# A change to a kernel

A Trainium2 kernel in Tile for eight cores. Each change is traced through the code before it is run; then its result is given, and at the end why.

## The inputs

From the reference program:

~~~python
kernel_name = 'mk_seq_postln_d1_jaxref_r8_e2594e'
~~~

The reference program's inputs, by name, type and shape, before any split over the cores:

~~~text
L0_attn_x: bfloat16 [4, 512, 128]
L0_attn_Wkqv: bfloat16 [16, 128, 264]
L0_attn_bkqv: bfloat16 [16, 264]
L0_attn_Wp: bfloat16 [128, 128]
L0_attn_bp: bfloat16 [128]
L0_ffn_router_ln_scale: bfloat16 [128]
L0_ffn_router_ln_bias: bfloat16 [128]
L0_ffn_router_w: bfloat16 [8, 128]
L0_ffn_router_b: bfloat16 [8]
L0_ffn_expert_ln_scale: bfloat16 [8, 128]
L0_ffn_expert_ln_bias: bfloat16 [8, 128]
L0_ffn_w1: bfloat16 [8, 512, 128]
L0_ffn_b1: bfloat16 [8, 512]
L0_ffn_w2: bfloat16 [8, 128, 512]
L0_ffn_b2: bfloat16 [8, 128]
~~~

## The kernel

This version passes the check below. Lines that stand in the diff are not repeated here, as marked.

~~~python
# ... lines 1 to 5 stand in the diff
I32 = mybir.dt.int32
# ... lines 7 to 12 stand in the diff
NE = 8
HID = 512
# ... lines 15 to 23 stand in the diff
    nc.vector.tensor_scalar(y[:], seed[:], -1.0, float(0x5F3759DF), op0=ALU.mult, op1=ALU.add)
    cur = y[:].bitcast(F32)
    for it in range(iters):
        t = pool.tile([128, n], F32, name=f"rs_t{it}")
        nc.vector.tensor_tensor(t[:], cur, cur, ALU.mult)
        t2 = pool.tile([128, n], F32, name=f"rs_u{it}")
        nc.vector.scalar_tensor_tensor(t2[:], t[:], -0.5, v, op0=ALU.mult, op1=ALU.mult)
        if it == iters - 1:
            dst = out
        else:
            nt = pool.tile([128, n], F32, name=f"rs_n{it}")
            dst = nt[:]
# ... lines 36 to 341 stand in the diff
~~~

## The check

Each version is built for the chip and then run in the instruction-level simulator with its race detector on. The run must end, and the outputs must be finite and agree with the reference within bounds. A version can fail by a data race, a semaphore race, a deadlock, NaN or inf, wrong values, a read of memory that it has not written, or a refusal by the build. The simulator fills memory that was never written with NaN and refuses most reads of bytes that still belong to an earlier tile. Tile gives a tile its slot at its first write; tiles of one tag take their slots in the order in which the code first writes them, while other ready work may be reordered; a deadlock over slots is found when the kernel is built.

## Change 1, to the kernel above

~~~diff
--- before.py
+++ after.py
@@ -1,5 +1,5 @@
 import concourse.bass as bass
-import concourse.tile as tile
+from contextlib import ExitStack
 from concourse import mybir
 BF = mybir.dt.bfloat16
 F32 = mybir.dt.float32
@@ -7,6 +7,7 @@
 U32 = mybir.dt.uint32
 ALU = mybir.AluOpType
 AF = mybir.ActivationFunctionType
+ET = mybir.EngineType
 D = 128
 NH = 16
 DH = 8
@@ -15,9 +16,18 @@
 SCALE = 1.0 / (128.0 ** 0.5)
 E1 = 1e-5
 E2 = 1e-6
+GROUPS = [list(range(8))]
 def input_shard_spec():
-    return {"L0_attn_x": (("core_a", "core_b"), None, None)}
-def rsqrt_newton(nc, pool, out, v, n, iters=3):
+    ex = ("core_a", "core_b", "hbm")
+    return {
+        "L0_attn_x": (("core_a", "core_b"), None, None),
+        "L0_ffn_expert_ln_scale": (ex, None),
+        "L0_ffn_expert_ln_bias": (ex, None),
+        "L0_ffn_w1": (ex, None, None),
+        "L0_ffn_b1": (ex, None),
+        "L0_ffn_w2": (ex, None, None),
+    }
+def rsqrt_newton(nc, pool, out, v, n, iters=2):
     seed = pool.tile([128, n], I32, name="rs_seed")
     nc.vector.tensor_scalar(seed[:], v.bitcast(I32), 1, None, op0=ALU.logical_shift_right)
     y = pool.tile([128, n], I32, name="rs_y")
@@ -36,306 +46,536 @@
         nc.vector.scalar_tensor_tensor(dst, t2[:], 1.5, cur, op0=ALU.add, op1=ALU.mult)
         cur = dst
 def kernel(tc, ins, outs):
-    nc = tc.nc
-    x = ins["L0_attn_x"][0]
-    Wkqv = ins["L0_attn_Wkqv"]
-    out = outs[0]
-    P = ExitPools(tc)
-    with P as pools:
-        cst, wrk, ps_s, ps_q, ps_pv = pools
-        build(tc, nc, ins, x, Wkqv, out, cst, wrk, ps_s, ps_q, ps_pv)
-class ExitPools:
-    def __init__(self, tc):
-        from contextlib import ExitStack
-        self.tc = tc
-        self.st = ExitStack()
-    def __enter__(self):
-        tc, st = self.tc, self.st
-        st.__enter__()
-        cst = st.enter_context(tc.sbuf_pool(name="cst", bufs=1))
-        wrk = st.enter_context(tc.sbuf_pool(name="wrk", bufs=2))
-        ps_s = st.enter_context(tc.psum_pool(name="ps_s", bufs=2))
-        ps_q = st.enter_context(tc.psum_pool(name="ps_q", bufs=3))
-        ps_pv = st.enter_context(tc.psum_pool(name="ps_pv", bufs=1))
-        return cst, wrk, ps_s, ps_q, ps_pv
-    def __exit__(self, *a):
-        return self.st.__exit__(*a)
-def build(tc, nc, ins, x, Wkqv, out, cst, wrk, ps_s, ps_q, ps_pv):
-    rows = cst.tile([64, 128], BF, name="rows")
-    xT = cst.tile([128, 1, 512], BF, name="xT")
-    wkT = cst.tile([128, 2, 2048], BF, name="wkT")
-    w1T = [cst.tile([128, 1, 2048], BF, name=f"w1T{i}") for i in range(2)]
-    w2T = [cst.tile([128, 4, 512], BF, name=f"w2T{i}") for i in range(2)]
-    wv = cst.tile([128, NH, DH], BF, name="wv")
-    wp = cst.tile([128, 128], BF, name="wp")
-    bprow = cst.tile([1, 128], BF, name="bprow")
-    rbrow = cst.tile([1, NE], BF, name="rbrow")
-    b1row = cst.tile([1, NE * HID], BF, name="b1row")
-    b2row = cst.tile([1, NE * D], BF, name="b2row")
-    wflat = Wkqv.rearrange("h d e -> (h d) e")
-    nc.sync.dma_start_transpose(xT[:], x[:, :])
-    for a, b in ((0, 256), (256, 1024), (1024, 2048)):
-        nc.sync.dma_start_transpose(wkT[:, :, a:b], wflat[a:b, 0:256])
-    w1f = ins["L0_ffn_w1"].rearrange("e h d -> (e h) d")
-    w2f = ins["L0_ffn_w2"].rearrange("e d h -> (e d) h")
-    for i in range(2):
-        nc.sync.dma_start_transpose(w1T[i][:], w1f[2048 * i:2048 * (i + 1), :])
-        nc.sync.dma_start_transpose(w2T[i][:], w2f[512 * i:512 * (i + 1), :])
-    g = nc.gpsimd
-    a = nc.scalar
-    a.dma_start(rows[0:16, :], ins["L0_attn_bkqv"][:, 128:256])
-    a.dma_start(wv[:], Wkqv[:, :, 256:264].rearrange("h d e -> d h e"))
-    g.dma_start(rows[16:24, :], ins["L0_ffn_expert_ln_scale"][:, :])
-    g.dma_start(rows[24:32, :], ins["L0_ffn_expert_ln_bias"][:, :])
-    g.dma_start(rows[32:40, :], ins["L0_ffn_router_w"][:, :])
-    g.dma_start(rows[40:41, :], ins["L0_ffn_router_ln_scale"].rearrange("(a d) -> a d", a=1))
-    g.dma_start(rows[41:42, :], ins["L0_ffn_router_ln_bias"].rearrange("(a d) -> a d", a=1))
-    with nc.allow_non_contiguous_dma(reason="bv row"):
-        g.dma_start(rows[42:43, :].rearrange("a (h e) -> a h e", h=NH),
-                    ins["L0_attn_bkqv"][:, 256:264].rearrange("(a h) e -> a h e", a=1))
-    g.dma_start(wp[:], ins["L0_attn_Wp"][:, :])
-    g.dma_start(bprow[:], ins["L0_attn_bp"].rearrange("(a d) -> a d", a=1))
-    g.dma_start(rbrow[:], ins["L0_ffn_router_b"].rearrange("(a d) -> a d", a=1))
-    g.dma_start(b1row[:], ins["L0_ffn_b1"].rearrange("(a e) h -> a (e h)", a=1))
-    g.dma_start(b2row[:], ins["L0_ffn_b2"].rearrange("(a e) h -> a (e h)", a=1))
-    ident = cst.tile([128, 128], BF, name="ident")
-    ident32 = cst.tile([128, 128], F32, name="ident32")
-    zer = cst.tile([128, 128], F32, name="zer")
-    onesrow = cst.tile([1, 128], BF, name="onesrow")
-    onesrow32 = cst.tile([1, 128], F32, name="onesrow32")
-    mboth = cst.tile([128, 2, 64], BF, name="mboth")
-    mneg = cst.tile([128, 2, 64], BF, name="mneg")
-    iota8 = cst.tile([128, NE], F32, name="iota8")
-    vaug = cst.tile([128, 4, NH, 9], BF, name="vaug")
-    nc.gpsimd.memset(zer[:], 0.0)
-    nc.gpsimd.affine_select(ident32[:], zer[:], pattern=[[-1, 128]], compare_op=ALU.not_equal,
-                            fill=1.0, base=0, channel_multiplier=1)
-    nc.vector.tensor_copy(ident[:], ident32[:])
-    nc.gpsimd.affine_select(mboth[:], zer[:].rearrange("p (a b) -> p a b", a=2),
-                            pattern=[[1, 2], [2, 64]], compare_op=ALU.is_ge,
-                            fill=-30000.0, base=0, channel_multiplier=-1)
-    nc.gpsimd.iota(iota8[:], pattern=[[1, NE]], base=0, channel_multiplier=0,
-                   allow_small_or_imprecise_dtypes=True)
-    nc.vector.memset(onesrow[:], 1.0)
-    nc.vector.memset(onesrow32[:], 1.0)
-    nc.gpsimd.memset(vaug[:, :, :, 8:9], 1.0)
-    j = nc.vector.partition_id() % 2
-    nc.vector.tensor_copy(mneg[:], mboth[:, bass.ds(j, 1), :].to_broadcast([128, 2, 64]))
-    cps = ps_q.tile([128, 64], BF, name="cps", tag="q")
-    nc.tensor.transpose(cps[:, 0:43], rows[0:43, :], ident[0:43, 0:43])
-    colb = cst.tile([128, 43], BF, name="colb")
-    nc.vector.tensor_copy(colb[:], cps[:, 0:43])
-    colf = cst.tile([128, 43], F32, name="colf")
-    nc.vector.tensor_copy(colf[:], cps[:, 0:43])
-    bqT = colb[:, 0:16]
-    lsT = colf[:, 16:24]
-    lbT = colf[:, 24:32]
-    rwT = colf[:, 32:40]
-    rsc = colf[:, 40:41]
-    rbc = colf[:, 41:42]
-    rwS = cst.tile([128, NE], F32, name="rwS")
-    nc.vector.tensor_scalar(rwS[:], rwT, rsc, None, op0=ALU.mult)
-    bvb = cst.tile([128, 128], BF, name="bvb")
-    nc.gpsimd.tensor_copy(bvb[:], colb[:, 42:43].to_broadcast([128, 128]))
-    rcp = ps_q.tile([1, NE], F32, name="rcp", tag="q")
-    nc.tensor.matmul(rcp[:], lhsT=rbc, rhs=rwT, start=True, stop=True)
-    rconst = cst.tile([1, NE], F32, name="rconst")
-    nc.vector.tensor_tensor(rconst[:], rcp[:], rbrow[:], ALU.add)
-    xq = cst.tile([128, 256], BF, name="xq")
-    nc.vector.tensor_copy(xq[:], xT[:, 0, :].rearrange("p (i two) -> p i two", two=2)[:, :, bass.ds(j, 1)]
-                          .rearrange("p i o -> p (i o)"))
-    vps = ps_q.tile([128, 4, 128], F32, name="vps", tag="q")
-    for k in range(4):
-        nc.tensor.matmul(vps[:, k, :], lhsT=xT[:, 0, 128 * k:128 * (k + 1)],
-                         rhs=wv[:].rearrange("p h e -> p (h e)"), start=True, stop=True)
-    nc.scalar.copy(vaug[:, :, :, 0:8], vps[:].rearrange("p k (h e) -> p k h e", h=NH))
-    pv = ps_pv.tile([128, 2, NH, 9], F32, name="pv")
-    qT = [None] * 8
-    c_sb = {}
-    def make_q(pr):
-        mp = ps_q.tile([128, 2, 128], F32, name="mp", tag="q")
+    with ExitStack() as st:
+        Kernel(tc, ins, outs, st).run()
+class Kernel:
+    def __init__(self, tc, ins, outs, st):
+        self.tc, self.nc, self.ins, self.out = tc, tc.nc, ins, outs[0]
+        self.cst = st.enter_context(tc.sbuf_pool(name="cst", bufs=1))
+        self.wrk = st.enter_context(tc.sbuf_pool(name="wrk", bufs=2))
+        self.ps_s = st.enter_context(tc.psum_pool(name="ps_s", bufs=2))
+        self.ps_q = st.enter_context(tc.psum_pool(name="ps_q", bufs=3))
+        self.ps_pv = st.enter_context(tc.psum_pool(name="ps_pv", bufs=1))
+    def c(self, shape, dt, name):
+        return self.cst.tile(shape, dt, name=name)
+    def setup(self):
+        nc, c, ins = self.nc, self.c, self.ins
+        g, a, v = nc.gpsimd, nc.scalar, nc.vector
+        wflat = ins["L0_attn_Wkqv"].rearrange("h d e -> (h d) e")
+        self.xn = c([128, 4, 128], BF, "xn")
+        self.wkT = c([128, 2, 2048], BF, "wkT")
+        self.w1T = c([128, 1, HID], BF, "w1T")
+        self.w2T = c([128, 4, 128], BF, "w2T")
+        self.wv = c([128, NH, DH], BF, "wv")
+        self.wp = c([128, 128], BF, "wp")
+        self.rbb = c([128, NE], BF, "rbb")
+        self.rowsA = c([128, 128], BF, "rowsA")
+        self.rowsB = c([128, 128], BF, "rowsB")
+        self.bppad = c([128, 128], BF, "bppad")
+        self.b1pad = c([128, HID], BF, "b1pad")
+        self.b2pad = c([128, D], BF, "b2pad")
+        self.ident = c([128, 128], BF, "ident")
+        self.ident32 = c([128, 128], F32, "ident32")
+        self.zer = c([128, 128], F32, "zer")
+        self.warm = c([128, 128], BF, "warm")
+        self.eps1 = c([128, 1], F32, "eps1")
+        self.e0 = c([128, 128], BF, "e0")
+        self.e0s = c([128, 128], BF, "e0s")
+        self.cmat = c([128, 128], F32, "cmat")
+        self.iota8 = c([128, NE], F32, "iota8")
+        self.c01 = c([1, 2], F32, "c01")
+        self.vaug = c([128, 4, NH, 9], BF, "vaug")
+        self.xT = c([128, 514], BF, "xT")
+        self.gpad = [c([128, 128], BF, f"gpad{i}") for i in range(2)]
+        self.pA = [c([128, 2, 2, 256], BF, f"pA{i}") for i in range(2)]
+        self.pB = [c([128, 2, 512], BF, f"pB{i}") for i in range(3)]
+        v.memset(self.warm[:], 0.0)
+        v.memset(self.rowsA[:], 0.0)
+        v.memset(self.eps1[:], E1)
+        nc.sync.dma_start(self.xn[:], self.ins["L0_attn_x"][0].rearrange("(k p) d -> p k d", p=128))
+        a.dma_start(self.rowsA[0:16, :], ins["L0_attn_bkqv"][:, 128:256])
+        a.dma_start(self.wv[:], ins["L0_attn_Wkqv"][:, :, 256:264].rearrange("h d e -> d h e"))
+        wk = self.wkT
+        for h0, n in ((0, 2), (2, 6), (8, 8)):
+            nc.sync.dma_start_transpose(wk[:, :, 128 * h0:128 * (h0 + n)],
+                                        wflat[128 * h0:128 * (h0 + n), 0:256])
+        nc.sync.dma_start_transpose(self.w1T[:], ins["L0_ffn_w1"][0])
+        nc.sync.dma_start_transpose(self.w2T[:], ins["L0_ffn_w2"][0])
+        g.memset(self.zer[:], 0.0)
+        g.affine_select(self.ident32[:], self.zer[:], pattern=[[-1, 128]], compare_op=ALU.not_equal,
+                        fill=1.0, base=0, channel_multiplier=1)
+        v.tensor_copy(self.ident[:], self.ident32[:])
+        v.memset(self.xT[:], 0.0)
+        v.memset(self.vaug[:, :, :, 8:9], 1.0)
+        v.memset(self.c01[:, 0:1], 0.0)
+        v.memset(self.c01[:, 1:2], 1.0)
+        pid = v.partition_id()
+        self.j = pid % 2
+        self.joff = (7 - pid) % 2
+        v.tensor_copy(self.vaug[0:1, 0, :, 8:9],
+                      self.c01[:, bass.ds(self.j, 1)].rearrange("p (a b) -> p a b", a=1).to_broadcast([1, NH, 1]))
+        tiny = c([1, 2], F32, "tiny")
+        a.activation(tiny[:], self.c01[:], AF.Exp)
+        g.memset(self.b1pad[:], 0.0)
+        for t_ in (self.rowsB, self.bppad, self.b2pad, self.gpad[0], self.gpad[1]):
+            g.memset(t_[:], 0.0)
+        for t_ in self.pB:
+            g.memset(t_[:, :, 0:64], 0.0)
+        for t_ in self.pA:
+            g.memset(t_[:, :, :, 0:64], 0.0)
+        row = lambda n: ins[n].rearrange("(a d) -> a d", a=1)
+        g.dma_start(self.rowsB[0:1, :], ins["L0_ffn_expert_ln_scale"][:, :])
+        g.dma_start(self.rowsB[1:2, :], ins["L0_ffn_expert_ln_bias"][:, :])
+        g.dma_start(self.b1pad[0:1, :], ins["L0_ffn_b1"][:, :])
+        g.dma_start(self.rowsB[2:10, :], ins["L0_ffn_router_w"][:, :])
+        g.dma_start(self.rowsB[10:11, :], row("L0_ffn_router_ln_scale"))
+        g.dma_start(self.rowsB[11:12, :], row("L0_ffn_router_ln_bias"))
+        with nc.allow_non_contiguous_dma(reason="value bias as one row"):
+            g.dma_start(self.rowsB[12:13, :].rearrange("a (h e) -> a h e", h=NH),
+                        ins["L0_attn_bkqv"][:, 256:264].rearrange("(a h) e -> a h e", a=1))
+        sy = nc.sync
+        sy.dma_start(self.wp[:], ins["L0_attn_Wp"][:, :])
+        sy.dma_start(self.bppad[0:1, :], row("L0_attn_bp"))
+        sy.dma_start(self.rbb[:], row("L0_ffn_router_b").to_broadcast([128, NE]))
+        sy.dma_start(self.b2pad[0:NE, :], ins["L0_ffn_b2"][:, :])
+    def prep_x(self):
+        nc = self.nc
+        self.pvbank = self.ps_pv.tile([128, 512], F32, name="pvbank")
+        self.pv = self.pvbank[:, 0:288].rearrange("p (t h c) -> p t h c", t=2, h=NH)
+        self.cs = {h0: self.c([128, n], F32, f"cs{h0}") for h0, n in ((0, 2), (2, 6), (8, 8))}
+        self.cs_of = {}
+        self.busy(20)
+        xps = self.ps_s.tile([128, 4, 128], BF, name="xps", tag="s")
+        for k in range(4):
+            nc.tensor.transpose(xps[:, k, :], self.xn[:, k, :], self.ident[:])
+        nc.vector.tensor_copy(self.xT[:, bass.ds(self.joff, 512)], xps[:].rearrange("p k n -> p (k n)"))
+        rp = self.ps_q.tile([128, 128], BF, name="rpA", tag="q")
+        nc.tensor.transpose(rp[:], self.rowsA[:], self.ident[:])
+        self.bqT = self.c([128, 16], BF, "bqT")
+        nc.scalar.copy(self.bqT[:], rp[:, 0:16])
+    def busy(self, n):
+        for _ in range(n):
+            self.nc.tensor.matmul(self.pvbank[:, 384:512], lhsT=self.warm[:, 0:128], rhs=self.warm[:, 0:128],
+                                  start=True, stop=True, skip_group_check=True)
+    def xq(self, lo, hi):
+        return self.xT[:, 1 + 2 * lo:2 * hi:2]
+    def make_v(self):
+        nc = self.nc
+        vps = self.ps_q.tile([128, 4, 128], F32, name="vps", tag="q")
+        for k in range(4):
+            nc.tensor.matmul(vps[:, k, :], lhsT=self.xT[:, 128 * k:128 * (k + 1)],
+                             rhs=self.wv[:].rearrange("p h e -> p (h e)"), start=True, stop=True)
+        nc.vector.tensor_copy(self.vaug[:, :, :, 0:8], vps[:].rearrange("p k (h e) -> p k h e", h=NH))
+    def make_c(self, h0, n):
+        nc = self.nc
+        cp = self.ps_q.tile([128, 16], F32, name="cp", tag="q")
+        for i in range(n):
+            h = h0 + i
+            nc.tensor.matmul(cp[:, i:i + 1], lhsT=self.wkT[:, 0, 128 * h:128 * h + 128],
+                             rhs=self.bqT[:, h:h + 1], start=True, stop=True)
+        nc.vector.tensor_copy(self.cs[h0][:], cp[:, 0:n])
+        for i in range(n):
+            self.cs_of[h0 + i] = self.cs[h0][:, i:i + 1]
+    def m_mm(self, dst, h):
+        self.nc.tensor.matmul(dst, lhsT=self.wkT[:, 1, 128 * h:128 * h + 128],
+                              rhs=self.wkT[:, 0, 128 * h:128 * h + 128], start=True, stop=True)
+    def first_m(self):
+        nc = self.nc
+        self.m0 = [self.c([128, 128], BF, f"m0_{i}") for i in range(2)]
+        mp = [self.ps_q.tile([128, 128], F32, name=f"mp0{i}", tag="q") for i in range(2)]
         for i in range(2):
-            h = 2 * pr + i
-            nc.tensor.matmul(mp[:, i, :], lhsT=wkT[:, 1, 128 * h:128 * h + 128],
-                             rhs=wkT[:, 0, 128 * h:128 * h + 128], start=True, stop=True)
-        m_sb = wrk.tile([128, 2, 128], BF, name="m_sb")
-        nc.vector.tensor_copy(m_sb[:], mp[:])
-        cp = ps_q.tile([128, 2, 1], F32, name="cp", tag="q")
+            self.m_mm(mp[i][:], i)
+        nc.vector.tensor_copy(self.m0[0][:], mp[0][:])
+        nc.scalar.copy(self.m0[1][:], mp[1][:])
+    def first_q(self):
+        nc = self.nc
+        qp = [self.ps_q.tile([128, 256], F32, name=f"qp0{i}", tag="q") for i in range(2)]
+        q = [self.c([128, 256], BF, f"q0_{i}") for i in range(2)]
         for i in range(2):
-            h = 2 * pr + i
-            nc.tensor.matmul(cp[:, i, :], lhsT=wkT[:, 0, 128 * h:128 * h + 128],
-                             rhs=bqT[:, h:h + 1], start=True, stop=True)
-        cs = wrk.tile([128, 2, 1], F32, name="cs")
-        nc.vector.tensor_copy(cs[:], cp[:])
-        qp = ps_q.tile([128, 2, 256], F32, name="qp", tag="q")
+            nc.tensor.matmul(qp[i][:], lhsT=self.m0[i][:], rhs=self.xq(0, 256), start=True, stop=True)
+        nc.vector.tensor_scalar(q[0][:], qp[0][:], self.cs_of[0], None, op0=ALU.add)
+        nc.scalar.activation(q[1][:], qp[1][:], AF.Identity, bias=self.cs_of[1])
+        self.qT[0] = [q[0][:], q[1][:]]
+    def make_m(self, pr, act=False):
+        nc = self.nc
+        mp = self.ps_q.tile([128, 256], F32, name="mp", tag="q")
         for i in range(2):
-            nc.tensor.matmul(qp[:, i, :], lhsT=m_sb[:, i, :], rhs=xq[:], start=True, stop=True)
-        q = cst.tile([128, 2, 256], BF, name=f"q{pr}")
-        nc.vector.tensor_tensor(q[:], qp[:], cs[:].to_broadcast([128, 2, 256]), ALU.add)
-        qT[pr] = q
-    def mask_mm(sp_cols, stop=True):
-        nc.tensor.matmul(sp_cols, lhsT=ident[:], rhs=mneg[:], start=False, stop=stop)
-    def attn_A(quad):
-        sp = ps_s.tile([128, 2, 512], F32, name="sA", tag="s")
-        for bk in range(2):
-            pr = 2 * quad + bk
+            self.m_mm(mp[:, 128 * i:128 * i + 128], 2 * pr + i)
+        m = self.wrk.tile([128, 256], BF, name="m_sb")
+        if act:
+            nc.scalar.copy(m[:], mp[:])
+        else:
+            nc.vector.tensor_copy(m[:], mp[:])
+        self.m[pr] = m
+    def make_q(self, pr):
+        nc = self.nc
+        m = self.m[pr]
+        qp = self.ps_q.tile([128, 2, 256], F32, name="qp", tag="q")
+        for i in range(2):
+            nc.tensor.matmul(qp[:, i, :], lhsT=m[:, 128 * i:128 * i + 128], rhs=self.xq(0, 256), start=True, stop=True)
+        q = self.c([128, 2, 256], BF, f"q{pr}")
+        h0 = max(h for h in self.cs if h <= 2 * pr)
+        cs = self.cs[h0][:, 2 * pr - h0:2 * pr - h0 + 2].rearrange("p (a b) -> p a b", b=1)
+        nc.vector.tensor_tensor(q[:], qp[:], cs.to_broadcast([128, 2, 256]), ALU.add)
+        self.qT[pr] = [q[:, 0, :], q[:, 1, :]]
+    KB = (3, 2, 0, 1)
+    def scores(self, u):
+        nc = self.nc
+        kind, n = u
+        sp = self.ps_s.tile([128, 2, 512], F32, name="s" + kind, tag="s")
+        self.sp[u] = sp
+        xk = lambda k: self.xT[:, 128 * k:128 * k + 128]
+        if kind == "A":
+            for bk in range(2):
+                q = self.qT[2 * n + bk]
+                for i in range(2):
+                    o = 192 * i
+                    nc.tensor.matmul(sp[:, bk, o:o + 64], lhsT=xk(1), rhs=q[i][:, 64:128], start=True, stop=True)
+                    nc.tensor.matmul(sp[:, bk, o + 64:o + 192], lhsT=xk(0), rhs=q[i][:, 0:128], start=True, stop=True)
+        else:
+            q = self.qT[n]
             for i in range(2):
-                o = 192 * i
-                nc.tensor.matmul(sp[:, bk, o:o + 128], lhsT=xT[:, 0, 0:128], rhs=qT[pr][:, i, 0:128],
-                                 start=(i == 0), stop=False)
-                nc.tensor.matmul(sp[:, bk, o + 128:o + 192], lhsT=xT[:, 0, 128:256], rhs=qT[pr][:, i, 64:128],
-                                 start=False, stop=False)
-                mask_mm(sp[:, bk, o:o + 256].rearrange("p (r c) -> p r c", r=2)[:, :, 0:64], stop=(i == 1))
-        pA = wrk.tile([128, 2, 2, 192], BF, name="pA")
-        nc.scalar.activation(pA[:], sp[:, :, 0:384].rearrange("p b (i c) -> p b i c", i=2), AF.Exp, scale=SCALE)
-        for bk in range(2):
-            for i in range(2):
-                h = 4 * quad + 2 * bk + i
-                nc.tensor.matmul(pv[:, 0, h, :], lhsT=pA[:, bk, i, 0:128], rhs=vaug[:, 0, h, :],
-                                 start=True, stop=False, skip_group_check=True)
-                nc.tensor.matmul(pv[64:128, 0, h, :], lhsT=pA[:, bk, i, 128:192], rhs=vaug[:, 1, h, :],
-                                 start=False, stop=True, skip_group_check=True)
-    def attn_B(pr):
-        sp = ps_s.tile([128, 2, 512], F32, name="sB", tag="s")
-        for i in range(2):
-            for k in range(3):
-                nc.tensor.matmul(sp[:, i, 128 * k:128 * k + 128], lhsT=xT[:, 0, 128 * k:128 * k + 128],
-                                 rhs=qT[pr][:, i, 128:256], start=(k == 0), stop=False)
-            nc.tensor.matmul(sp[:, i, 384:448], lhsT=xT[:, 0, 384:512], rhs=qT[pr][:, i, 192:256],
-                             start=False, stop=False)
-            mask_mm(sp[:, i, 256:512].rearrange("p (r c) -> p r c", r=2)[:, :, 0:64])
-        pB = wrk.tile([128, 2, 448], BF, name="pB")
-        nc.scalar.activation(pB[:], sp[:, :, 0:448], AF.Exp, scale=SCALE)
-        for i in range(2):
-            h = 2 * pr + i
-            for k in range(3):
-                nc.tensor.matmul(pv[:, 1, h, :], lhsT=pB[:, i, 128 * k:128 * k + 128], rhs=vaug[:, k, h, :],
-                                 start=(k == 0), stop=False, skip_group_check=True)
-            nc.tensor.matmul(pv[64:128, 1, h, :], lhsT=pB[:, i, 384:448], rhs=vaug[:, 3, h, :],
-                             start=False, stop=True, skip_group_check=True)
-    def mid(t):
-        st = {}
+                nc.tensor.matmul(sp[:, i, 0:64], lhsT=xk(3), rhs=q[i][:, 192:256], start=True, stop=True)
+                for n_, k in enumerate(self.KB[1:]):
+                    nc.tensor.matmul(sp[:, i, 64 + 128 * n_:192 + 128 * n_], lhsT=xk(k), rhs=q[i][:, 128:256],
+                                     start=True, stop=True)
+    def exps(self, u):
+        nc = self.nc
+        kind, n = u
+        sp = self.sp[u]
+        lst = self.pA if kind == "A" else self.pB
+        p = lst[self.cnt[kind] % len(lst)]
+        self.cnt[kind] += 1
+        self.pt[u] = p
+        if kind == "A":
+            nc.scalar.activation(p[:, :, :, 64:256], sp[:, :, 0:384].rearrange("p b (i c) -> p b i c", i=2),
+                                 AF.Exp, scale=SCALE)
+            d = p[:].rearrange("p b i c -> p (b i) c")[:, :, 64:192]
+            m = 4
+        else:
+            nc.scalar.activation(p[:, :, 64:512], sp[:, :, 0:448], AF.Exp, scale=SCALE)
+            d = p[:, :, 64:192]
+            m = 2
+        d = d.rearrange("p b (a c) -> p b a c", a=2)
+        nc.gpsimd.affine_select(d, d, pattern=[[0, m], [0, 2], [2, 64]], compare_op=ALU.is_ge,
+                                fill=0.0, base=1, channel_multiplier=-1)
+    def pvs(self, u):
+        nc = self.nc
+        kind, n = u
+        p = self.pt[u]
+        for i in range(4 if kind == "A" else 2):
+            if kind == "A":
+                h = 4 * n + i
+                blocks = [(p[:, i // 2, i % 2, 0:128], 1), (p[:, i // 2, i % 2, 128:256], 0)]
+                t = 0
+            else:
+                h = 2 * n + i
+                blocks = [(p[:, i, 128 * n_:128 * n_ + 128], k) for n_, k in enumerate(self.KB)]
+                t = 1
+            for x_, (lhs, k) in enumerate(blocks):
+                nc.tensor.matmul(self.pv[:, t, h, :], lhsT=lhs, rhs=self.vaug[:, k, h, :],
+                                 start=(x_ == 0), stop=(x_ == len(blocks) - 1), skip_group_check=True)
+    def small(self):
+        nc = self.nc
+        g = nc.gpsimd
+        cps = self.ps_q.tile([128, 128], BF, name="cps", tag="q")
+        nc.tensor.transpose(cps[:], self.rowsB[:], self.ident[:])
+        colf = self.c([128, 16], F32, "colf")
+        nc.vector.tensor_copy(colf[:], cps[:, 0:16])
+        lb128 = self.c([128, 1], F32, "lb128")
+        ae = self.c([128, 128], F32, "ae")
+        self.aeh = self.c([128, 128], BF, "aeh")
+        self.ael = self.c([128, 128], BF, "ael")
+        self.rwS = self.c([128, NE], F32, "rwS")
+        self.bvb = self.c([128, 128], BF, "bvb")
+        self.rbcb = self.c([128, 128], F32, "rbcb")
+        self.rwT = colf[:, 2:10]
+        yield
+        g.tensor_scalar(lb128[:], colf[:, 1:2], 1.0 / 128.0, 0.0, op0=ALU.mult, op1=ALU.add)
+        g.tensor_scalar(ae[:], self.cmat[:], colf[:, 0:1], lb128[:], op0=ALU.mult, op1=ALU.add)
+        yield
+        g.tensor_copy(self.aeh[:], ae[:])
+        g.tensor_tensor(self.ael[:], ae[:], self.aeh[:], ALU.subtract)
+        yield
+        g.tensor_scalar(self.rwS[:], self.rwT, colf[:, 10:11], 0.0, op0=ALU.mult, op1=ALU.add)
+        g.tensor_copy(self.bvb[:], colf[:, 12:13].to_broadcast([128, 128]))
+        yield
+        g.tensor_copy(self.rbcb[:], colf[:, 11:12].to_broadcast([128, 128]))
+        yield
+        rcp = self.ps_q.tile([128, NE], F32, name="rcp", tag="q")
+        nc.tensor.matmul(rcp[:], lhsT=self.rbcb[:], rhs=self.rwT, start=True, stop=True)
+        self.rcb = self.c([128, NE], F32, "rcb")
+        nc.vector.tensor_tensor(self.rcb[:], rcp[:], self.rbb[:], ALU.add)
+    def expert(self):
+        nc = self.nc
+        wps = self.ps_q.tile([128, HID], F32, name="wps", tag="q")
+        nc.tensor.matmul(wps[:], lhsT=self.aeh[:], rhs=self.w1T[:, 0, :], start=True, stop=False)
+        nc.tensor.matmul(wps[:], lhsT=self.ael[:], rhs=self.w1T[:, 0, :], start=False, stop=False)
+        nc.tensor.matmul(wps[:], lhsT=self.e0s[:], rhs=self.b1pad[:], start=False, stop=True)
+        self.w1m = self.c([128, HID], BF, "w1m")
+        nc.vector.tensor_copy(self.w1m[:], wps[:])
+    def mid(self, t):
+        nc, wrk = self.nc, self.wrk
+        v, g = nc.vector, nc.gpsimd
+        pv = self.pv
+        yp = self.ps_q.tile([128, 128], F32, name="yp", tag="q")
+        nc.tensor.matmul(yp[:], lhsT=self.xq(128 * t, 128 * t + 128), rhs=self.ident[:], start=True, stop=False)
+        nc.tensor.matmul(yp[:], lhsT=self.e0[:], rhs=self.bppad[:], start=False, stop=False)
+        nc.tensor.matmul(yp[:], lhsT=self.bvb[:], rhs=self.wp[:], start=False, stop=False)
         rc = wrk.tile([128, NH, 1], F32, name="rc")
-        nc.vector.reciprocal(rc[:], pv[:, t, :, 8:9])
+        v.reciprocal(rc[:], pv[:, t, :, 8:9])
         sa = wrk.tile([128, NH, DH], BF, name="sa")
-        nc.vector.tensor_tensor(sa[:], pv[:, t, :, 0:8], rc[:].to_broadcast([128, NH, DH]), ALU.mult)
-        sp = ps_q.tile([128, 128], BF, name="saTp", tag="q")
-        nc.tensor.transpose(sp[:], sa[:].rearrange("p h e -> p (h e)"), ident[:])
+        v.tensor_tensor(sa[:], pv[:, t, :, 0:8], rc[:].to_broadcast([128, NH, DH]), ALU.mult)
+        yield
+        sp = self.ps_q.tile([128, 128], BF, name="saTp", tag="q")
+        nc.tensor.transpose(sp[:], sa[:].rearrange("p h e -> p (h e)"), self.ident[:])
         saT = wrk.tile([128, 128], BF, name="saT")
-        nc.vector.tensor_copy(saT[:], sp[:])
-        yp = ps_q.tile([128, 128], F32, name="yp", tag="q")
-        nc.tensor.matmul(yp[:], lhsT=xq[:, 128 * t:128 * t + 128], rhs=ident[:], start=True, stop=False)
-        nc.tensor.matmul(yp[:], lhsT=onesrow[:], rhs=bprow[:], start=False, stop=False)
-        nc.tensor.matmul(yp[:], lhsT=bvb[:], rhs=wp[:], start=False, stop=False)
-        nc.tensor.matmul(yp[:], lhsT=saT[:], rhs=wp[:], start=False, stop=True)
+        v.tensor_copy(saT[:], sp[:])
+        yield
+        nc.tensor.matmul(yp[:], lhsT=saT[:], rhs=self.wp[:], start=False, stop=True)
         bs = wrk.tile([128, 6], F32, name="bs")
-        nc.vector.bn_stats(bs[:], yp[:])
+        v.bn_stats(bs[:], yp[:])
         mv = wrk.tile([128, 2], F32, name="mv")
-        nc.vector.bn_aggr(mv[:], bs[:])
+        v.bn_aggr(mv[:], bs[:])
         u = wrk.tile([128, 2], F32, name="u")
-        nc.vector.tensor_scalar(u[:, 0:1], mv[:, 1:2], 1.0, E1, op0=ALU.mult, op1=ALU.add)
-        nc.vector.tensor_scalar(u[:, 1:2], mv[:, 1:2], 1.0 + E2, E1 * E2, op0=ALU.mult, op1=ALU.add)
+        v.tensor_scalar(u[:, 0:1], mv[:, 1:2], 1.0, E1, op0=ALU.mult, op1=ALU.add)
+        v.tensor_scalar(u[:, 1:2], mv[:, 1:2], 1.0 + E2, E1 * E2, op0=ALU.mult, op1=ALU.add)
         r = wrk.tile([128, 2], F32, name="r")
         rsqrt_newton(nc, wrk, r[:], u[:], 2)
-        x1 = cst.tile([128, 128], F32, name=f"x1_{t}")
         xh = wrk.tile([128, 128], F32, name="xh")
-        nc.vector.tensor_scalar(xh[:], yp[:], mv[:, 0:1], r[:, 1:2], op0=ALU.subtract, op1=ALU.mult)
-        nc.vector.tensor_scalar(x1[:], yp[:], mv[:, 0:1], r[:, 0:1], op0=ALU.subtract, op1=ALU.mult)
-        xp = ps_q.tile([128, 128], F32, name="xhTp", tag="q")
-        nc.tensor.transpose(xp[:], xh[:], ident32[:])
+        v.tensor_scalar(xh[:], yp[:], mv[:, 0:1], r[:, 1:2], op0=ALU.subtract, op1=ALU.mult)
+        x1 = self.c([128, 128], F32, f"x1_{t}")
+        self.xhb[t] = self.c([128, 128], BF, f"xhb{t}")
+        yield
+        xp = self.ps_q.tile([128, 128], F32, name="xhTp", tag="q")
+        nc.tensor.transpose(xp[:], xh[:], self.ident32[:])
+        v.tensor_scalar(self.xhb[t][:], xp[:], 1.0, None, op0=ALU.add)
         xhT = wrk.tile([128, 128], F32, name="xhT")
-        nc.vector.tensor_copy(xhT[:], xp[:])
-        z = cst.tile([128, NE, 128], BF, name=f"z{t}")
-        for e in range(NE):
-            eng = nc.vector if e in (0, 4) else nc.gpsimd
-            eng.tensor_scalar(z[:, e, :], xhT[:], lsT[:, e:e + 1], lbT[:, e:e + 1], op0=ALU.mult, op1=ALU.add)
-        lp = ps_q.tile([128, NE], F32, name="lp", tag="q")
-        nc.tensor.matmul(lp[:], lhsT=xhT[:], rhs=rwS[:], start=True, stop=False)
-        nc.tensor.matmul(lp[:], lhsT=onesrow32[:], rhs=rconst[:], start=False, stop=True)
+        v.tensor_copy(xhT[:], xp[:])
+        v.tensor_scalar(x1[:], yp[:], mv[:, 0:1], r[:, 0:1], op0=ALU.subtract, op1=ALU.mult)
+        yield
+        lp = self.ps_q.tile([128, NE], F32, name="lp", tag="q")
+        nc.tensor.matmul(lp[:], lhsT=xhT[:], rhs=self.rwS[:], start=True, stop=True)
         lg = wrk.tile([128, NE], F32, name="lg")
-        nc.vector.tensor_copy(lg[:], lp[:])
+        v.tensor_tensor(lg[:], lp[:], self.rcb[:], ALU.add)
         m8 = wrk.tile([128, 8], F32, name="m8")
         i8 = wrk.tile([128, 8], U32, name="i8")
-        nc.vector.max_with_indices(m8[:], i8[:], lg[:])
+        v.max_with_indices(m8[:], i8[:], lg[:])
+        dm = wrk.tile([128, 1], F32, name="dm")
+        v.tensor_tensor(dm[:], m8[:, 0:1], m8[:, 1:2], ALU.subtract)
         i8f = wrk.tile([128, 2], F32, name="i8f")
-        nc.vector.tensor_copy(i8f[:], i8[:, 0:2])
-        dm = wrk.tile([128, 1], F32, name="dm")
-        nc.vector.tensor_tensor(dm[:], m8[:, 0:1], m8[:, 1:2], ALU.subtract)
+        v.tensor_copy(i8f[:], i8[:, 0:2])
+        yield
         th = wrk.tile([128, 1], F32, name="th")
         nc.scalar.activation(th[:], dm[:], AF.Tanh, scale=0.5)
         gg = wrk.tile([128, 2], F32, name="gg")
-        nc.vector.tensor_scalar(gg[:, 0:1], th[:], 0.5, 0.5, op0=ALU.mult, op1=ALU.add)
-        nc.vector.tensor_scalar(gg[:, 1:2], th[:], -0.5, 0.5, op0=ALU.mult, op1=ALU.add)
+        v.tensor_scalar(gg[:, 0:1], th[:], 0.5, 0.5, op0=ALU.mult, op1=ALU.add)
+        v.tensor_scalar(gg[:, 1:2], th[:], -0.5, 0.5, op0=ALU.mult, op1=ALU.add)
         g1 = wrk.tile([128, NE], F32, name="g1")
-        nc.vector.tensor_scalar(g1[:], iota8[:], i8f[:, 0:1], gg[:, 0:1], op0=ALU.is_equal, op1=ALU.mult)
+        v.tensor_scalar(g1[:], self.iota8[:], i8f[:, 0:1], gg[:, 0:1], op0=ALU.is_equal, op1=ALU.mult)
         g2 = wrk.tile([128, NE], F32, name="g2")
-        nc.vector.tensor_scalar(g2[:], iota8[:], i8f[:, 1:2], gg[:, 1:2], op0=ALU.is_equal, op1=ALU.mult)
-        gt = cst.tile([128, NE], F32, name=f"gt{t}")
-        nc.vector.tensor_tensor(gt[:], g1[:], g2[:], ALU.add)
-        return x1, z, gt
-    def ffn(t, x1, z, gt):
-        acc = x1
-        for ep in range(NE // 2):
-            hp = ps_s.tile([128, 2, 512], F32, name="hp", tag="s")
-            for k in range(2):
-                e = 2 * ep + k
-                for c in range(4):
-                    nc.tensor.matmul(hp[:, k, 128 * c:128 * c + 128],
-                                     lhsT=w1T[e // 4][:, 0, 512 * (e % 4) + 128 * c:512 * (e % 4) + 128 * c + 128],
-                                     rhs=z[:, e, :], start=(c == 0), stop=False)
-                for c in range(4):
-                    nc.tensor.matmul(hp[:, k, 128 * c:128 * c + 128],
-                                     lhsT=b1row[:, 512 * e + 128 * c:512 * e + 128 * c + 128],
-                                     rhs=onesrow[:], start=False, stop=(c == 3))
-            hs = wrk.tile([128, 2, 4, 128], BF, name="hs")
-            nc.scalar.activation(hs[:].rearrange("p k c n -> p k (c n)"), hp[:], AF.Gelu)
-            for k in range(2):
-                e = 2 * ep + k
-                yp = ps_q.tile([128, 128], F32, name="ype", tag="q")
-                nc.tensor.matmul(yp[:], lhsT=onesrow[:], rhs=b2row[:, 128 * e:128 * e + 128], start=True, stop=False)
-                for c in range(4):
-                    nc.tensor.matmul(yp[:], lhsT=hs[:, k, c, :], rhs=w2T[e // 4][:, c, 128 * (e % 4):128 * (e % 4) + 128],
-                                     start=False, stop=(c == 3))
-                na = wrk.tile([128, 128], F32, name=f"acc{t}")
-                nc.vector.scalar_tensor_tensor(na[:], yp[:], gt[:, e:e + 1], acc[:], op0=ALU.mult, op1=ALU.add)
-                acc = na
+        v.tensor_scalar(g2[:], self.iota8[:], i8f[:, 1:2], gg[:, 1:2], op0=ALU.is_equal, op1=ALU.mult)
+        gt = self.c([128, NE], F32, f"gt{t}")
+        v.tensor_tensor(gt[:], g1[:], g2[:], ALU.add)
+        self.gt[t] = gt
+        gp = self.gpad[t]
+        g.tensor_copy(gp[:, 0:NE], gt[:])
+        self.acc[t] = x1
+        yield
+        gtp = self.ps_q.tile([128, 128], BF, name="gtp", tag="q")
+        nc.tensor.transpose(gtp[:], gp[:], self.ident[:])
+        gT = wrk.tile([128, 128], BF, name="gT")
+        v.tensor_copy(gT[:], gtp[:])
+        yield
+        bp2 = self.ps_q.tile([128, 128], F32, name="bp2", tag="q")
+        nc.tensor.matmul(bp2[:], lhsT=gT[:], rhs=self.b2pad[:], start=True, stop=True)
+        acc = wrk.tile([128, 128], F32, name=f"acc{t}")
+        v.tensor_tensor(acc[:], bp2[:], self.acc[t][:], ALU.add)
+        self.acc[t] = acc
+    def w1(self, t, ep):
+        nc = self.nc
+        hp = self.ps_s.tile([128, 2, 512], F32, name="hp", tag="s")
+        for k in range(2):
+            e = 2 * ep + k
+            for cc in range(4):
+                nc.tensor.matmul(hp[:, k, 128 * cc:128 * cc + 128], lhsT=self.w1all[:, e, 128 * cc:128 * cc + 128],
+                                 rhs=self.xhb[t][:], start=True, stop=True)
+        self.hp[t, ep] = hp
+    def gelu(self, t, ep):
+        hs = self.wrk.tile([128, 2, 4, 128], BF, name="hs")
+        self.nc.scalar.activation(hs[:].rearrange("p k c n -> p k (c n)"), self.hp[t, ep][:], AF.Gelu)
+        self.hs[t, ep] = hs
+    def w2(self, t, ep):
+        nc = self.nc
+        hs = self.hs[t, ep]
+        yp = self.ps_q.tile([128, 2, 128], F32, name="ype", tag="q")
+        for k in range(2):
+            e = 2 * ep + k
+            for cc in range(4):
+                nc.tensor.matmul(yp[:, k, :], lhsT=hs[:, k, cc, :], rhs=self.w2all[:, e, 128 * cc:128 * cc + 128],
+                                 start=(cc == 0), stop=(cc == 3))
+        self.yp[t, ep] = yp
+    def stt(self, t, ep):
+        yp = self.yp[t, ep]
+        for k in range(2):
+            e = 2 * ep + k
+            na = self.wrk.tile([128, 128], F32, name=f"acc{t}")
+            self.nc.vector.scalar_tensor_tensor(na[:], yp[:, k, :], self.gt[t][:, e:e + 1], self.acc[t][:],
+                                                op0=ALU.mult, op1=ALU.add)
+            self.acc[t] = na
+    def ln_out(self, t):
+        nc, wrk = self.nc, self.wrk
+        v = nc.vector
+        acc = self.acc[t]
         bs = wrk.tile([128, 6], F32, name="bs")
-        nc.vector.bn_stats(bs[:], acc[:])
+        v.bn_stats(bs[:], acc[:])
         mv = wrk.tile([128, 2], F32, name="mv")
-        nc.vector.bn_aggr(mv[:], bs[:])
-        u = wrk.tile([128, 1], F32, name="u2")
-        nc.vector.tensor_scalar(u[:], mv[:, 1:2], E1, None, op0=ALU.add)
+        v.bn_aggr(mv[:], bs[:])
         r = wrk.tile([128, 1], F32, name="r2")
-        rsqrt_newton(nc, wrk, r[:], u[:], 1)
-        mine = cst.tile([128, 128], BF, name=f"mine{t}")
-        nc.vector.tensor_scalar(mine[:], acc[:], mv[:, 0:1], r[:], op0=ALU.subtract, op1=ALU.mult)
-        return mine
-    for pr in range(4):
-        make_q(pr)
-    attn_A(0)
-    attn_B(0)
-    attn_B(1)
-    attn_A(1)
-    make_q(4)
-    make_q(5)
-    attn_B(2)
-    make_q(6)
-    make_q(7)
-    attn_B(3)
-    attn_A(2)
-    attn_A(3)
-    mA = mid(0)
-    for pr in range(4, 8):
-        attn_B(pr)
-    every = [cst.tile([128, 8, 128], BF, name=f"every{t}") for t in range(2)]
-    oA = ffn(0, *mA)
-    mB = mid(1)
-    oB = ffn(1, *mB)
-    mines = [oA, oB]
-    ov = out.rearrange("b (t p j) d -> t p b j d", t=2, j=2)
-    with tc.collective(replica_groups=[list(range(8))], shared_outs=[every[0][:], every[1][:]], sems=2) as cc:
-        for t in range(2):
-            cc.remote_dma_broadcast_einops(every[t][:], mines[t][:], remote_sem=cc.sems[t], repeat="R p f -> S p R f")
-        for t in range(2):
-            cc.wait_inc(cc.sems[t], 16, acquire=[every[t][:]])
-            nc.sync.dma_start(out=ov[t], in_=every[t][:].rearrange("p (b j) d -> p b j d", j=2))
+        if t == 0:
+            u = wrk.tile([128, 1], F32, name="u2")
+            v.tensor_scalar(u[:], mv[:, 1:2], E1, None, op0=ALU.add)
+            rsqrt_newton(nc, wrk, r[:], u[:], 1)
+        else:
+            sd = wrk.tile([128, 1], F32, name="sd")
+            nc.scalar.activation(sd[:], mv[:, 1:2], AF.Sqrt, bias=self.eps1[:])
+            v.reciprocal(r[:], sd[:])
+        self.mine[t] = self.c([128, 128], BF, f"mine{t}")
+        v.tensor_scalar(self.mine[t][:], acc[:], mv[:, 0:1], r[:], op0=ALU.subtract, op1=ALU.mult)
+    def run(self):
+        tc, nc = self.tc, self.nc
+        self.m, self.qT, self.sp, self.pt, self.cnt = {}, {}, {}, {}, {"A": 0, "B": 0}
+        self.xhb, self.gt, self.acc, self.mine = {}, {}, {}, {}
+        self.hp, self.hs, self.yp = {}, {}, {}
+        with tc.manual_schedule(engines={ET.PE, ET.DVE, ET.Activation, ET.Pool, ET.SP}):
+            self.body()
+    def body(self):
+        tc, nc = self.tc, self.nc
+        self.setup()
+        g = nc.gpsimd
+        g.affine_select(self.e0[:], self.zer[:], pattern=[[0, 128]], compare_op=ALU.not_equal,
+                        fill=1.0, base=0, channel_multiplier=1)
+        g.tensor_scalar(self.e0s[:], self.e0[:], 1.0 / 128.0, 0.0, op0=ALU.mult, op1=ALU.add)
+        g.tensor_scalar(self.cmat[:], self.ident32[:], -1.0 / 128.0, 0.0, op0=ALU.add, op1=ALU.add)
+        g.iota(self.iota8[:], pattern=[[1, NE]], base=0, channel_multiplier=0,
+               allow_small_or_imprecise_dtypes=True)
+        self.prep_x()
+        A, B = (lambda n: ("A", n)), (lambda n: ("B", n))
+        units = [B(0), B(1), A(0), B(2), B(3), A(1), B(4), B(5), A(2), A(3), B(6), B(7)]
+        m_at = {0: 3, 1: 4, 2: 5, 3: 6, 4: 7}
+        q_at = {0: 2, 2: 3, 3: 4, 4: 5, 5: 6, 6: 7}
+        sm = self.small()
+        md = None
+        self.busy(2)
+        self.first_m()
+        self.make_c(0, 2)
+        self.busy(3)
+        self.first_q()
+        self.busy(4)
+        self.make_m(1, act=True)
+        self.scores(units[0])
+        self.make_c(2, 6)
+        self.make_m(2)
+        self.make_q(1)
+        self.make_v()
+        self.w1all = self.c([128, NE, HID], BF, "w1all")
+        self.w2all = self.c([128, NE, HID], BF, "w2all")
+        gather = tc.collective(replica_groups=GROUPS, shared_outs=[self.w1all[:], self.w2all[:]], sems=2)
+        cc = None
+        for i, u in enumerate(units):
+            self.exps(u)
+            if i + 1 < len(units):
+                self.scores(units[i + 1])
+            if i in q_at:
+                self.make_q(q_at[i])
+            if i in m_at:
+                self.make_m(m_at[i])
+            if i >= 1:
+                self.pvs(units[i - 1])
+            if i == 1:
+                cc = gather.__enter__()
+            if i == 0:
+                next(sm)
+                next(sm)
+                next(sm)
+            if i == 2:
+                self.make_c(8, 8)
+            if i == 3:
+                self.expert()
+                next(sm, None)
+            if i == 4:
+                cc.remote_dma_broadcast_einops(self.w1all[:], self.w1m[:], remote_sem=cc.sems[0],
+                                               repeat="R p f -> S p R f")
+                next(sm, None)
+            if i == 5:
+                cc.remote_dma_broadcast_einops(self.w2all[:], self.w2T[:].rearrange("p c d -> p (c d)"),
+                                               remote_sem=cc.sems[1], repeat="R p f -> S p R f")
+                next(sm, None)
+            if i == 10:
+                md = self.mid(0)
+                next(md)
+            if i == 11:
+                next(md)
+                next(md)
+        cc.wait_inc(cc.sems[0], 16, acquire=[self.w1all[:]])
+        cc.wait_inc(cc.sems[1], 16, acquire=[self.w2all[:]])
+        gather.__exit__(None, None, None)
+        self.pvs(units[-1])
+        self.busy(14)
+        next(md)
+        m1 = self.mid(1)
+        next(m1)
+        self.w1(0, 0)
+        next(md)
+        next(m1)
+        self.w1(0, 1)
+        self.gelu(0, 0)
+        next(md)
+        next(m1)
+        self.gelu(0, 1)
+        self.w2(0, 0)
+        next(md)
+        next(m1)
+        self.w1(0, 2)
+        next(md, None)
+        next(m1)
+        self.stt(0, 0)
+        self.gelu(0, 2)
+        self.w2(0, 1)
+        next(m1)
+        self.w1(0, 3)
+        self.stt(0, 1)
+        next(m1)
+        self.gelu(0, 3)
+        self.w2(0, 2)
+        self.w1(1, 0)
+        self.stt(0, 2)
+        next(m1, None)
+        self.gelu(1, 0)
+        self.w2(0, 3)
+        self.w1(1, 1)
+        self.stt(0, 3)
+        self.ln_out(0)
+        self.gelu(1, 1)
+        self.w2(1, 0)
+        self.w1(1, 2)
+        self.stt(1, 0)
+        self.gelu(1, 2)
+        self.w2(1, 1)
+        self.w1(1, 3)
+        self.stt(1, 1)
+        self.gelu(1, 3)
+        self.w2(1, 2)
+        self.stt(1, 2)
+        self.w2(1, 3)
+        self.stt(1, 3)
+        self.ln_out(1)
+        every = [self.c([128, 8, 128], BF, f"every{t}") for t in range(2)]
+        ov = self.out.rearrange("b (t p j) d -> t p b j d", t=2, j=2)
+        with tc.collective(replica_groups=GROUPS, shared_outs=[every[0][:], every[1][:]], sems=2) as cc:
+            for t in range(2):
+                cc.remote_dma_broadcast_einops(every[t][:], self.mine[t][:], remote_sem=cc.sems[t],
+                                               repeat="R p f -> S p R f")
+            for t in range(2):
+                cc.wait_inc(cc.sems[t], 16, acquire=[every[t][:]])
+                nc.sync.dma_start(out=ov[t], in_=every[t][:].rearrange("p (b j) d -> p b j d", j=2))
~~~

### Trace

1. Hunks, in order.
 - Imports: `ExitStack`, `ET`, `GROUPS`.
 - `input_shard_spec` now gives each core one expert's ln scale and bias, w1, b1 and w2; `rsqrt_newton` defaults to 2 iterations.
 - The builder becomes class `Kernel` under `tc.manual_schedule`. PSUM is unchanged: tag "s" 2 slots of 2 banks, "q" 3 of 1, `pvbank` 1; total 8.
 - `xT` becomes [128,514] with a dynamic column offset. Masking moves after the exp, into `pA`/`pB`.
 - `expert` folds scale, bias and b1 into `w1m`. A first collective gathers `w1all`/`w2all`.
 - `mid`, `w1`, `gelu`, `w2`, `stt` are interleaved by generators; the output collective stays.

2. Token placement. With pid even, j=0 and `(7 - pid) % 2` is 1; with pid odd it is 0. Column c holds token c-joff. `1 + 2 * lo:2 * hi:2` gives 256 columns for (0,256), the last at 511, and token 2i+j in both parities. The dynamic write ends at column 512 of 514. For j=0 column 0 is a zero pad: `self.vaug[0:1, 0, :, 8:9]` takes `c01[:, j]`=0, and its value row is zero, so the pad adds nothing to numerator or denominator.

3. Does the mask match the new layout? Key column c is allowed when c <= 1+2i. A: `xk(1)` with queries 64..127 gives p <= 1+2c, and `xk(0)` with queries 0..63 gives the same. Both lie in columns 64:192 of `p`, where `base=1`, pattern 2, multiplier -1 says exactly that. B: k=3 with queries 192..255 and k=2 with 128..191 give the same relation; k=0 and k=1 need no mask. `KB=(3,2,0,1)` places them at 0:128, 128:256, 256:384, 384:512, with 0:64 zeroed once. Score columns end at 448 of 512. The weights are right.

4. PSUM written-bits. Score, `vps`, `cp` and `w1` matmuls are each start and stop, so a cleared zero region loses no sum. In `pvs` the blocks of one head are consecutive on PE, which the Trainium skill's TensorE page says completes matmuls in program order. `busy` writes columns 384:512 of the same bank only between closed groups; `pv` uses 0:288. `yp` stays open from the first to the third segment of `mid`, but owns its bank. Nothing clears its bits.

5. Could DVE reading `pv[:, 0]` meet PE writing `pv[:, 1]` in the same bank? Both are one tile; the tracker serializes same-bank pairs of different engines. `manual_schedule` names an issue order and no line removes those dependencies.

6. Generators. `small` has 5 yields: i=0 runs three segments (`aeh`, `ael` written), i=3 runs `expert`, then `rwS`, `bvb`; i=4 `rbcb`; i=5 `rcb`. All precede `mid`. `mid` has 7 yields: md takes 1 at i=10, 2 and 3 at i=11, then 4 before `w1(0, 0)` reads `xhb[0]`; 8 ends before `stt(0, 0)` reads `acc`. m1 reaches 4 before `w1(1, 0)`, 6 for `gt[1]`, 8 before `stt(1, 0)`. At i=10 `pvs(units[9])`, the last A unit, precedes `mid(0)`; `pvs(units[-1])` precedes `mid(1)`. No name is read early.

7. Query supply. `units[3]`=B(2) is scored at i=2, q2 made at i=0. B(3) at i=3, q3 at i=2. B(4) at i=5, q4 at i=3, whose `cs[8]` came at i=2. A(3) at i=8, q7 at i=6. `m_sb`, 2 slots: m3 at i=0 follows q1, m4 at i=1 follows q2, m5 follows q3, m6 follows q4, m7 follows q5. No producer is missing.

8. Slot deadlock in tag "q" is the sharpest question, since engines run in the written order. Sequence from i=10: yp0, saTp0, xhTp0, yp1, lp0, saTp1, ype(0,0), gtp0, xhTp1, bp2, lp1. At ype(0,0), yp1 is held until `x1`, written after xhTp1; with strict rotation it would need yp1's own slot and stall. Slots come from a free pool, though: lp0 was released by `lg` and saTp1 by `saT`, both written earlier. gtp0 finds yp1 and ype live, one free; xhTp1 takes gtp0's after `gT`; bp2 and lp1 follow after `x1`. Never more than three are live, and each needed release is earlier in the text.

9. Tag "s": scores i+1 need exp i-1, already written; `w1(0, 2)` follows `gelu(0, 0)`, `w1(0, 3)` follows `gelu(0, 1)`, `w1(1, 0)` follows `gelu(0, 2)`. `hs`: `gelu(0, 2)` follows `w2(0, 0)`, `gelu(1, 0)` follows `w2(0, 2)`. `acc{t}` is a chain over two slots. These orders are acyclic.

10. The folded expert. `ae[p,m]` = (I-1/128)·ls[p]+lb[p]/128, so `w1m` summed against xh+1 gives ls·w1·xh + lb·w1 + b1, since xh sums to zero over the features. `aeh`+`ael` keep the fold above bf16 precision; the rest is bf16 rounding of `w1m` and `xhb`. Two Newton steps leave about 5e-6 relative error. b2 enters through `gT` times `b2pad`. Values agree within ordinary bf16 error.

11. The gather. Each core sends one [128,512] block per tensor into R, as the output broadcast does with its own block, and waits 16 on a separate semaphore each. Expert index and rank use the same core order that the batch/parity output uses: b outer, j inner. Sends at i=4 and i=5 precede both waits, so no core waits for the gathered blocks before sending. `w1all` is read only after `acquire=[self.w1all[:]]`. Transposes against remote sends are serialized by the scheduler. The internals of the collective inside `manual_schedule` are not printed.

12. Initialisation and operands. `rowsA`, `rowsB`, `bppad`, `b1pad`, `b2pad`, `gpad` are cleared before partial writes; three `wkT` pieces cover 2048 columns. GpSimd operands (`colf`, `ae`, `d`, `gt`) are all SBUF. Transposes keep the input dtype; the F32 pair uses `ident32`. The stride-2 stationary operand is within the column-step range of the Trainium skill's TensorE page.

13. Weighing. No fault follows from the printed lines. The riskiest accesses are `w2(0, 0)` taking a "q" slot with yp1 held, closed by `lg` and `saT` releasing theirs earlier, and the early read of gathered weights, closed by the two `wait_inc` lines. The forecast is a pass, with residual doubt on slots and on the open collective.

Verdict before the run: it passes the check (chance of passing: 77 in 100).

### Result

The version passed the check.

## Why change 1 passed

A near version read memory that it had not written, or went out of bounds:

~~~text
concourse.bass_interp.WorkerFailure: Worker process crashed during simulation: 1 (exit code 1), 2 (exit code 1), 3 (exit code 1), 4 (exit code 1), 5 (exit code 1), 6 (exit code 1), 7 (exit code 1), 8 (exit code 1)
Worker 1 raised RuntimeError: Attempt to read data for sbuf tensor cs8_198 (id: 40) accessed memory that's uninitialized
(The other workers' errors are in this exception's `raised`, and on stderr.)
~~~

From that version to this one:

~~~diff
--- before.py
+++ after.py
@@ -499,6 +499,7 @@
                 next(sm)
                 next(sm)
+            if i == 2:
+                self.make_c(8, 8)
             if i == 3:
-                self.make_c(8, 8)
                 self.expert()
                 next(sm, None)
~~~

The easiest break is the order of `self.make_c(8, 8)` and `self.make_q(4)`. `prep_x` creates all three `self.cs` tiles, so the name exists before any value does. For pair 4, `h0 = max(h for h in self.cs if h <= 2 * pr)` gives 8, and the add reads columns 0:2 of `cs8`. `q_at` holds `3: 4`, so that read is traced at i = 3, before the `if i == 3` block of the same trip.

The near version had `self.make_c(8, 8)` inside that block, after the read. A write traced later cannot become the read's source. Its message, uninitialized data in `cs8_198`, names that tile. The message names no instruction, but in the printed lines `make_q(4)` is the only reader of `cs8` traced before that write.

Here `if i == 2:` runs `self.make_c(8, 8)` one trip earlier. Its `tensor_copy` writes all 8 columns of `cs8`, covering pairs 4 to 7. Pair 3, made earlier in that trip, takes `cs2` at columns 4:6, already written by `make_c(2, 6)` before the loop. The rule comes from the code's trace order and the check's ban on reading unwritten memory; the message confirms it.

On a chip. No chip run of this version is shown, and a pass in the simulator leaves that open.

The trace in hindsight. The forecast was right. Step 7 decided it: q4 is made at i=3, "whose `cs[8]` came at i=2", exactly the order that the near version had reversed. It named the producer but did not remark that the read stands ahead of the `if i == 3` block, and step 13 ranked the "q" slots and the gathered weights as riskier. Step 11 rested partly on a guess: that expert index and rank use the same core order, and on collective internals that are not printed. The pass settles for the simulator the doubts about slots and the open collective.

To carry over. When a loop issues producers and consumers by trip tables, place each within its trip: a tile created up front lets a consumer read it before the producer, written lower in the same trip, has filled it.
